# A change to a kernel

A Trainium2 kernel in raw Bass. Each change is traced through the code before it is run; then its result is given, and at the end why.

## The inputs

From the reference program:

~~~python
kernel_name = 'mk_decoder_preln_d1_seqx_r4_5aa9d0'
~~~

The reference program's inputs, by name, type and shape:

~~~text
x: float32 [8, 100, 256]
ctx_1024: float32 [8, 361, 256]
L0_attn_Wq: float32 [256, 256]
L0_attn_bq: float32 [256]
L0_attn_Wk: float32 [256, 256]
L0_attn_bk: float32 [256]
L0_attn_Wv: float32 [256, 256]
L0_attn_bv: float32 [256]
L0_attn_Wo: float32 [256, 256]
L0_attn_bo: float32 [256]
L0_attn_token_positions: int32 [512]
L0_xattn_W: float32 [256, 256]
L0_xattn_b: float32 [256]
L0_ffn_Wg: float32 [256, 8]
L0_ffn_W1: float32 [8, 256, 512]
L0_ffn_W2: float32 [8, 512, 256]
~~~

## The kernel

This version passes the check below. Parts that the changes do not touch are left out, as marked.

~~~python
import concourse.bass as bass
from concourse import mybir
from concourse.alu_op_type import AluOpType as ALU
from contextlib import ExitStack
B, S, D = 8, 100, 256
ROW = D + 2
H, DK = 16, 16
M = 361
E, F = 8, 512
KC = D // 128
FC = F // 128
MC = [128, 128, M - 256]
CAP = B * S // E
EPS = 1e-5
QKW = 2 * D
STACK = 64 + 3 * DK
VW = DK + 1
ROUNDS = (CAP + 7) // 8
SLOT = 128
NT = (B * S + E * (SLOT - 1)) // SLOT
NL = (B * S + SLOT - 1) // SLOT
R16 = 0
RA, RB = 64, 72
RSP = 80
RTOT, RLOW = 144, 208
RCW = 272
def decoder_layer(nc, x, ctx_t, ctx_n, wqkv_t, wo_t, biases, rope, w_x, b_x, wg, w1, w2,
                  ident, causal, router_const, tie_order, before, steps, out):
    fp32, bf16, fp16 = mybir.dt.float32, mybir.dt.bfloat16, mybir.dt.float16
    ACT = mybir.ActivationFunctionType
    AX = mybir.AxisListType
    stack = ExitStack()
    with stack:
        def sb(name, shape, dt=fp32):
            return stack.enter_context(nc.sbuf_tensor(name, shape, dt))
        def pb(name, shape):
            return stack.enter_context(nc.psum_tensor(name, shape, fp32))
        def sem(name):
            return stack.enter_context(nc.semaphore(name))
        xs = sb("xs", [S, B, ROW])
# ... lines 41 to 43 left out
        bias = sb("bias", [S, 4 * D])
# ... lines 45 to 87 left out
        smax = sb("smax", [S, 4, 4])
        big = sb("big", [S, 2 * H * S])
        sm = big[:, 0:H * S].rearrange("p (i h s) -> p i h s", i=4, h=4)
# ... lines 91 to 157 left out
        def pair(width, dt=fp32):
            words = width * (1 if dt is fp32 else 2) // (1 if dt is fp32 else 4)
            tiles = []
            for _ in range(2):
                at = taken[0]
                taken[0] += words
                tiles.append(old_ctx[:, at:at + words] if dt is fp32 else old_ctx[:, at:at + words].bitcast(dt))
            return tiles
# ... lines 166 to 171 left out
        x_sorted = nc.dram_tensor("x_sorted", (NT * SLOT, D), fp32)[:]
        r_sorted = nc.dram_tensor("r_sorted", (NT * SLOT, ROW), fp32)[:]
        out_rows = out.rearrange("b s d -> (b s) d")
        scores = pb("scores", [128, 4, 512])
        bank = [scores[:, i, :] for i in range(4)] + [pb(f"bank{i}", [128, 512])[:] for i in range(4, 8)]
        ld = {n: sem("ld_" + n) for n in
              ("x0", "x", "ident", "wqkv", "rope", "bias", "mask", "wo", "wx", "ctx", "rc")}
# ... lines 179 to 185 left out
        z_ready, zT_made, zT_kept = sem("z_ready"), sem("zT_made"), sem("zT_kept")
        qk_made, v_made, v_kept = sem("qk_made"), sem("v_made"), sem("v_kept")
        rope_step, rope_made, qk_ready = sem("rope_step"), sem("rope_made"), sem("qk_ready")
        xb_ready = sem("xb_ready")
        hi_ready, lo_ready = sem("hi_ready"), sem("lo_ready")
        qkT_made, qkT_kept = sem("qkT_made"), sem("qkT_kept")
        v_step, v_ready = sem("v_step"), sem("v_ready")
        s_made, smax_made, sm_made, p_ready = sem("s_made"), sem("smax_made"), sem("sm_made"), sem("p_ready")
        pT_made, ph_kept, pT_kept, av_made = (sem(n) for n in ("pT_made", "ph_kept", "pT_kept", "av_made"))
        rec_made, o_ready = sem("rec_made"), sem("o_ready")
        oT_made, oT_kept = sem("oT_made"), sem("oT_kept")
        y_made, x1_ready = sem("y_made"), sem("x1_ready")
# ... lines 198 to 220 left out
        def pipeline(eng, last_lag, body):
            def at(i):
                return lambda lag: (i - lag) if 0 <= i - lag < B else None
            for i in range(last_lag + 1):
                body(at(i))
            with eng.Fori(last_lag + 1, B) as i:
                body(lambda lag: i - lag if lag else i)
            for i in range(B, B + last_lag):
                body(at(i))
        def tile_pipeline(eng, step, three_experts=lambda t: [None] * 3):
            def peeled(i, first_tile, e):
                a, b, c = [i - lag if 0 <= i - lag < NT else None for lag in range(3)]
                step(a, b, c, i % 2, [None if t is None else e[t - first_tile] for t in (b, c)])
# ... lines 234 to 243 left out
        def every_second(eng, s, tile, k, past=0):
            n = (16 * (tile // 2 + 1 - past)) if isinstance(tile, int) else (tile - k) * 8 + 16 * (1 - past)
            at_least(eng, s[k], n)
        def at_least(eng, s, value, most=None):
            if isinstance(value, int):
                if most is not None:
                    value = min(value, most)
                if value <= 0:
                    return
            eng.wait_ge(s, value)
        def inverse_deviation(pool, k, b, done):
            pool.wait_ge(mv_made[k], b + 1)
            nc.gpsimd.tensor_add(veps[k][:], mv[k][:, 1:2], eps[:]).then_inc(veps_made[k], 1)
            pool.wait_ge(veps_made[k], b + 1)
            at_least(pool, done, b)
            nc.gpsimd.tensor_tensor(rstd[k][:], veps[k][:], mhalf[:], ALU.pow).then_inc(rstd_made[k], 1)
        def first(b):
            return isinstance(b, int) and b == 0
        def pT_bank(g):
            return bank[5 - g % 2][0:S, 0:4 * S].rearrange("p (h s) -> p h s", h=4)
        def qkT_bank(k):
            return bank[5 - k].bitcast(fp16)[:, 0:H // 2 * S].rearrange("p (j s) -> p j s", j=H // 2)
        def head(n):
            return 2 * (n % (H // 2)) + n // (H // 2)
        block = stack.enter_context(nc.Block())
        @block.sync
        def _(sp):
            sp.dma_start(xs[:, 0, 0:D], x[0]).then_inc(ld["x0"], 16)
            sp.dma_start(idf[:], ident).then_inc(ld["ident"], 16)
            sp.dma_start(wqkv[:], wqkv_t).then_inc(ld["wqkv"], 16)
            sp.dma_start(bias[:], biases.partition_broadcast(S)).then_inc(ld["bias"], 16)
            sp.dma_start(rope_sb[:], rope).then_inc(ld["rope"], 16)
            sp.dma_start(caus, causal).then_inc(ld["mask"], 16)
            sp.dma_start(xs[:, 1:, 0:D], x[1:].rearrange("b s d -> s b d")).then_inc(ld["x"], 16)
            sp.dma_start(wo[:], wo_t).then_inc(ld["wo"], 16)
            sp.dma_start(wx[:], w_x).then_inc(ld["wx"], 16)
# ... lines 280 to 285 left out
            def weights(e):
                at_least(sp, w_low, 2 * e)
                sp.dma_start(w1_in[:], w1[:, bass.ds(e * KC, KC), :]).then_inc(w_in[0], 16)
                sp.dma_start(w2_in[:], w2[:, bass.ds(e * FC, FC), :]).then_inc(w_in[1], 16)
# ... lines 290 to 301 left out
            def load_x(t, k):
                at_least(sp, xT_made, t - 1)
                sp.dma_start(xg[k], x_sorted[bass.ds(t * SLOT, SLOT), :]).then_inc(xg_loaded[k], 16)
            def load_r(t, k):
                at_least(sp, out_ready, t - 1)
                sp.dma_start(rg[k], r_sorted[bass.ds(t * SLOT, SLOT), :]).then_inc(rg_loaded[k], 16)
# ... lines 308 to 319 left out
            load_r(NT - 1, 1)
        def swapped(ap):
            return ap.rearrange("p (n j) -> p n j", j=2)
        @block.gpsimd
        def _(pool):
            nc.gpsimd.memset(eps[:], EPS).then_inc(pool_set, 1)
            nc.gpsimd.memset(mhalf[:], -0.5).then_inc(pool_set, 1)
            pool.wait_ge(pool_set, 2)
            inverse_deviation(pool, 0, 0, z_ready)
            nc.gpsimd.memset(ones[:], 1.0)
            nc.gpsimd.memset(one_row[:], 1.0).then_inc(pool_set, 1)
            nc.gpsimd.memset(blank[:, 0:D + 1], 0.0).then_inc(pool_set, 1)
            nc.gpsimd.memset(blank[:, D + 1:ROW], float(B * S)).then_inc(pool_set, 1)
            pool.wait_ge(ld["bias"], 16)
            pool.wait_ge(ld["rope"], 16)
            nc.gpsimd.tensor_mul(rb[:], bias[:, 0:QKW], rope_sb[:, 0])
            for j in range(2):
                last = nc.gpsimd.tensor_mul(swapped(rb2)[:, :, j], swapped(bias[:, 0:QKW])[:, :, 1 - j],
                                            swapped(rope_sb[:, 1])[:, :, j])
            last.then_inc(rb_step, 1)
            pool.wait_ge(rb_step, 1)
            nc.gpsimd.tensor_add(rb[:], rb[:], rb2).then_inc(rb_step, 1)
            pool.wait_ge(rb_step, 2)
            def body(on):
                b = on(1)
                if b is not None:
                    pool.wait_ge(rope_made, b + 1)
                    at_least(pool, lo_ready, 2 * b)
                    nc.gpsimd.tensor_add(qk[:], t1[:], rb[:]).then_inc(qk_ready, 1)
                b = on(0)
                if b is not None:
                    if not first(b):
                        inverse_deviation(pool, 0, b, z_ready)
                b = on(1)
                if b is not None:
                    for k in range(2):
                        pool.wait_ge(hi_ready, 2 * b + k + 1)
                        nc.gpsimd.tensor_sub(st[:, k, :, 2 - k, :],
                                             qk[:, k * D:(k + 1) * D].rearrange("p (h d) -> p h d", h=H),
                                             st[:, k, :, 0, :]).then_inc(lo_ready, 1)
                    if first(b):
                        pool.wait_ge(ld["wx"], 48)
                        for c in range(KC):
                            nc.gpsimd.tensor_copy(bxw[:, c], bx[:, c:c + 1].to_broadcast([128, S])
                                                  ).then_inc(pool_set, 1)
                    pool.wait_ge(z_ready, b + 1)
                    nc.gpsimd.tensor_add(xs[:, b, 0:D], xs[:, b, 0:D], bias[:, 3 * D:]).then_inc(xb_ready, 1)
                b = on(2)
                if b is not None:
                    vv = v[:].rearrange("p (h d) -> p h d", h=H)
                    pool.wait_ge(v_step, b + 1)
                    nc.gpsimd.tensor_sub(vl[:, :, 0:DK], vv, vh[:, :, 0:DK]).then_inc(v_ready, 1)
                    for k, (src, high, low) in enumerate(((w1_in, w1h, w1l), (w2_in, w2h, w2l))):
                        pool.wait_ge(w_high, 2 * b + k + 1)
                        nc.gpsimd.tensor_sub(low[:, b], src[:], high[:, b]).then_inc(w_low, 1)
            pipeline(pool, 4, body)
            def body(on):
                b = on(0)
                if b is not None:
                    inverse_deviation(pool, 1, b, z2_ready)
                b = on(3)
                if b is not None:
                    inverse_deviation(pool, 2, b, z3_ready)
                    pool.wait_ge(z3_ready, b + 1)
                    nc.gpsimd.tensor_copy(z3a[:, b, :], z3).then_inc(z3_stored, 1)
            pipeline(pool, 4, body)
            pool.wait_ge(z3_stored, B)
            pool.wait_ge(blanked, 32 * NT)
            pool.wait_ge(pos_ready, 1)
            for b in range(B):
                nc.gpsimd.indirect_dma_start(x_sorted, bass.IndirectOffsetOnAxis(pos[:, b:b + 1], 0),
                                             z3a[:, b, :], None).then_inc(scattered, 16)
            pool.wait_ge(r_ready, 1)
            for b in range(B):
                nc.gpsimd.indirect_dma_start(r_sorted, bass.IndirectOffsetOnAxis(pos[:, b:b + 1], 0),
                                             xs[:, b, :], None).then_inc(r_scattered, 16)
            def store(t, k):
                pool.wait_ge(out_ready, t + 1)
                pool.sem_inc(waited_pool, 1)
                nc.gpsimd.indirect_dma_start(out_rows, bass.IndirectOffsetOnAxis(idx[k][:], 0), res[k], None,
                                             bounds_check=B * S - 1, oob_is_err=False).then_inc(out_done[k], 16)
            with pool.Fori(0, NT - 1, 2) as t:
# ... lines 402 to 406 left out
        def _(act):
# ... lines 408 to 412 left out
            def body(on):
                b = on(1)
                if b is not None:
                    act.wait_ge(zT_made, b + 1)
                    at_least(act, v_made, b)
                    nc.scalar.copy(zT[:].rearrange("p c s -> p (c s)"), bank[6][:, 0:KC * S]).then_inc(zT_kept, 1)
                b = on(2)
                if b is not None:
                    act.wait_ge(qkT_made, b + 1)
                    at_least(act, s_made, b)
                    for k, dst in ((0, sTq[:, :, 0:S]), (1, sTk[:])):
                        nc.scalar.copy(dst[0:STACK], qkT_bank(k)[0:STACK]).then_inc(qkT_kept, 1)
                b = on(4)
                if b is not None:
                    act.wait_ge(oT_made, b + 1)
                    at_least(act, y_made, b)
                    nc.scalar.copy(oT[:].rearrange("p c s -> p (c s)"), bank[4][:, 0:KC * S]).then_inc(oT_kept, 1)
                b = on(3)
                def high_parts(*groups):
                    for g in groups:
                        act.wait_ge(pT_made, 4 * b + g + 1)
                        at_least(act, av_made, 4 * b + g - 1)
                        nc.scalar.copy(ph[:, g % 2, :, 0:S], pT_bank(g)).then_inc(ph_kept, 1)
                if b is not None:
                    high_parts(0, 1)
                b = on(1)
                if b is not None:
                    if first(b):
                        act.wait_ge(pads_set, 6)
                    act.wait_ge(qk_ready, b + 1)
                    at_least(act, qkT_made, b)
                    for k in range(2):
                        nc.scalar.copy(st[:, k, :, 0:2 + k:1 + k, :],
                                       qk[:, k * D:(k + 1) * D].rearrange("p (h o d) -> p h o d", h=H, o=1
                                                                          ).to_broadcast([S, H, 2, DK])
                                       ).then_inc(hi_ready, 1)
                b = on(3)
                if b is not None:
                    high_parts(2, 3)
                b = on(2)
                if b is not None:
                    act.wait_ge(sm_made, b + 1)
                    at_least(act, pT_made, 4 * b)
                    nc.scalar.activation(pr.rearrange("p h s -> p (h s)"),
                                         sm.rearrange("p i h s -> p (i h s)"), ACT.Exp).then_inc(p_ready, 1)
                    act.wait_ge(v_kept, b + 1)
                    at_least(act, av_made, 4 * b)
                    nc.scalar.copy(vh[:, :, 0:DK], v[:].rearrange("p (h d) -> p h d", h=H)).then_inc(v_step, 1)
                    for k, (src, high) in enumerate(((w1_in, w1h), (w2_in, w2h))):
                        act.wait_ge(w_in[k], 16 * (b + 1))
                        nc.scalar.copy(high[:, b], src[:]).then_inc(w_high, 1)
            pipeline(act, 4, body)
            act.wait_ge(v_made, B)
            act.wait_ge(m_kept, 1)
            def body(on):
                b = on(3)
                if b is not None:
                    act.wait_ge(p2T_made, b + 1)
                    at_least(act, al_made, b)
                    nc.scalar.copy(p2T[:, 0:2].rearrange("p c s -> p (c s)"), bank[3][:, 0:2 * S]
                                   ).then_inc(p2T_kept, 1)
                    nc.scalar.copy(p2T[0:MC[2], 2], bank[3][0:MC[2], 2 * S:3 * S]).then_inc(p2T_kept, 1)
                b = on(1)
                if b is not None:
                    act.wait_ge(z2T_made, b + 1)
                    at_least(act, g_made, b)
                    nc.scalar.copy(zT[:].rearrange("p c s -> p (c s)"), bank[0][:, 0:KC * S]).then_inc(z2T_kept, 1)
                b = on(4)
                if b is not None:
                    act.wait_ge(z3T_made, b + 1)
                    at_least(act, lg_made, b)
                    nc.scalar.copy(z3c[:].rearrange("p c s -> p (c s)"), bank[5][:, 0:KC * S]).then_inc(z3T_kept, 1)
                b = on(2)
                if b is not None:
                    act.wait_ge(nb_ready, b + 1)
                    at_least(act, p2T_made, b)
                    at_least(act, r2_made, b)
                    nc.scalar.activation(p2, bank[2][0:S, 0:M], ACT.Exp, bias=nb[:],
                                         accum_out=l2[:]).then_inc(p2_ready, 1)
                b = on(1)
                if b is not None:
                    act.wait_ge(g_made, b + 1)
                    at_least(act, a_made, b)
                    for c in range(KC):
                        nc.scalar.activation(gT[:, c], bank[1][:, c * S:(c + 1) * S], ACT.Identity,
                                             bias=wb[:, c:c + 1]).then_inc(g_kept, 1)
            pipeline(act, 4, body)
            act.wait_ge(route_step, 2)
# ... lines 501 to 512 left out
                    at_least(act, f_made, b - 1)
                    nc.scalar.copy(hh[1 - k], hT[1 - k]).then_inc(hh_made, 1)
            tile_pipeline(act, step)
        @block.vector
        def _(dve):
            def statistics(k, b, done):
                if first(b):
                    dve.wait_ge(ld["x0"], 16)
                else:
                    dve.wait_ge(ld["x"], 16)
                dve.sem_inc(waited, 1)
                nc.vector.bn_stats(stats[k][:], xs[:, b, 0:D]).then_inc(stats_made[k], 1)
                dve.wait_ge(stats_made[k], b + 1)
                at_least(dve, done, b)
                dve.sem_inc(waited, 1)
                nc.vector.bn_aggr(mv[k][:], stats[k][:]).then_inc(mv_made[k], 1)
            def normalised(k, b, zb, done, reader):
                dve.wait_ge(rstd_made[k], b + 1)
                at_least(dve, reader, b)
                nc.vector.tensor_scalar(zb, xs[:, b, 0:D], mv[k][:, 0:1], rstd[k][:],
                                        ALU.subtract, ALU.mult).then_inc(done, 1)
            for t, value in ((st, 0.0), (sTq, 0.0), (vh, 1.0), (vl, 0.0), (ph, 0.0), (pl, 0.0)):
                nc.vector.memset(t[:], value).then_inc(pads_set, 1)
            def body(on):
                b = on(1)
                if b is not None:
                    if first(b):
                        dve.wait_ge(ld["rope"], 16)
                    dve.wait_ge(qk_made, b + 1)
                    at_least(dve, qk_ready, b)
                    q = bank[6][0:S, 0:QKW]
                    nc.vector.tensor_tensor(t1[:], q, rope_sb[:, 0], ALU.mult)
                    for j in range(2):
                        last = nc.vector.tensor_tensor(swapped(t2[:])[:, :, j], swapped(q)[:, :, 1 - j],
                                                       swapped(rope_sb[:, 1])[:, :, j], ALU.mult)
                    last.then_inc(rope_step, 1)
                    dve.wait_ge(rope_step, b + 1)
                    nc.vector.tensor_tensor(t1[:], t1[:], t2[:], ALU.add).then_inc(rope_made, 1)
                b = on(2)
                if b is not None:
                    if first(b):
                        dve.wait_ge(ld["bias"], 16)
                    dve.wait_ge(v_made, b + 1)
                    at_least(dve, v_ready, b)
                    nc.vector.tensor_tensor(v[:], bank[7][0:S, 0:D], bias[:, 2 * D:3 * D],
                                            ALU.add).then_inc(v_kept, 1)
                    dve.wait_ge(s_made, b + 1)
                    sv = scores[0:S, :, 0:4 * S].rearrange("p i (h s) -> p i h s", h=4)
                    nc.vector.tensor_reduce(smax[:], sv, AX.X, ALU.max).then_inc(smax_made, 1)
                    dve.wait_ge(smax_made, b + 1)
                    at_least(dve, p_ready, b)
                    nc.vector.tensor_tensor(sm, sv, smax[:].unsqueeze(3).to_broadcast([S, 4, 4, S]),
                                            ALU.subtract).then_inc(sm_made, 1)
                b = on(3)
                def low_parts(*groups):
                    for g in groups:
                        dve.wait_ge(ph_kept, 4 * b + g + 1)
                        nc.vector.tensor_tensor(pl[:, g % 2, :, 0:S], pT_bank(g), ph[:, g % 2, :, 0:S],
                                                ALU.subtract).then_inc(pT_kept, 1)
                if b is not None:
                    low_parts(0, 1)
                b = on(0)
                if b is not None:
                    statistics(0, b, z_ready)
                b = on(3)
                if b is not None:
                    low_parts(2, 3)
                    dve.wait_ge(av_made, 4 * b + 4)
                    ov = scores[0:S, :, 4 * S:4 * (S + VW)].rearrange("p i (n d) -> p i n d", n=4)
                    nc.vector.reciprocal(rec[:], ov[:, :, :, DK]).then_inc(rec_made, 1)
                    dve.wait_ge(rec_made, b + 1)
                    at_least(dve, oT_made, b)
                    nc.vector.tensor_tensor(o[:].rearrange("p (i n d) -> p i n d", i=4, n=4), ov[:, :, :, 0:DK],
                                            rec[:].unsqueeze(3).to_broadcast([S, 4, 4, DK]),
                                            ALU.mult).then_inc(o_ready, 1)
                b = on(0)
                if b is not None:
                    normalised(0, b, z[:], z_ready, zT_made)
                b = on(4)
                if b is not None:
                    dve.wait_ge(y_made, b + 1)
                    dve.wait_ge(xb_ready, b + 1)
                    nc.vector.tensor_tensor(xs[:, b, 0:D], bank[7][0:S, D:2 * D], xs[:, b, 0:D],
                                            ALU.add).then_inc(x1_ready, 1)
            pipeline(dve, 4, body)
            dve.wait_ge(m_made, 1)
            dve.wait_ge(blanked, 32 * NT)
            for c in range(KC):
                nc.vector.tensor_copy(mx[:, c], bank[c][:, 0:D])
                nc.vector.tensor_copy(wb[:, c:c + 1], bank[c][:, D:D + 1])
            nc.vector.tensor_copy(bb[:], bank[0][0:S, D + 1:D + 2]).then_inc(m_kept, 1)
            def body(on):
                b = on(3)
                if b is not None:
                    dve.wait_ge(p2_ready, b + 1)
                    nc.vector.reciprocal(r2[:], l2[:]).then_inc(r2_made, 1)
                b = on(0)
                if b is not None:
                    dve.wait_ge(x1_ready, b + 1)
                    statistics(1, b, z2_ready)
                b = on(2)
                if b is not None:
                    dve.wait_ge(a_made, b + 1)
                    nc.vector.tensor_reduce(mx1[:], bank[2][0:S, 0:M], AX.X, ALU.max).then_inc(mx_step, 1)
                    dve.wait_ge(c_kept, b + 1)
                    dve.wait_ge(mx_step, 2 * b + 1)
                    nc.vector.tensor_tensor(mc[:], mx1[:], cq[:], ALU.add).then_inc(mx_step, 1)
                    dve.wait_ge(mx_step, 2 * b + 2)
                    at_least(dve, p2_ready, b)
                    nc.vector.tensor_tensor(nb[:], cq[:], mc[:], ALU.subtract).then_inc(nb_ready, 1)
                b = on(0)
                if b is not None:
                    if first(b):
                        dve.wait_ge(zT_made, B)
                    normalised(1, b, z[:], z2_ready, z2T_made)
                b = on(3)
                if b is not None:
                    dve.wait_ge(r2_made, b + 1)
                    dve.wait_ge(al_made, b + 1)
                    nc.vector.scalar_tensor_tensor(xs[:, b, 0:D], bank[4][0:S, 0:D], r2[:], xs[:, b, 0:D],
                                                   ALU.mult, ALU.add).then_inc(x2_ready, 1)
                    dve.wait_ge(x2_ready, b + 1)
                    statistics(2, b, z3_ready)
                    normalised(2, b, z3, z3_ready, z3T_made)
                b = on(4)
                if b is not None:
                    dve.wait_ge(lg_made, b + 1)
                    nc.vector.tensor_copy(lg[:, b, :], bank[6][0:S, 0:E]).then_inc(lg_kept, 1)
                b = on(1)
                if b is not None:
                    dve.wait_ge(g_made, b + 1)
                    dve.wait_ge(g_kept, 2 * b + 2)
                    at_least(dve, nb_ready, b)
                    nc.vector.tensor_tensor(cq[:], bank[1][0:S, 2 * S:2 * S + 1], bb[:], ALU.add).then_inc(c_kept, 1)
            pipeline(dve, 4, body)
            steps = [0]
            def link(ins):
                steps[0] += 1
                ins.then_inc(route_step, 1)
                dve.wait_ge(route_step, steps[0])
            def over_e(ap):
                return ap.unsqueeze(1).to_broadcast([S, E, B])
            by_b = lambda t: t[:].rearrange("p e b -> p b e")
            dve.wait_ge(lg_kept, B)
            link(nc.vector.tensor_reduce(lmax[:], lg[:], AX.X, ALU.max))
            link(nc.vector.tensor_tensor(lgm[:], lg[:], lmax[:].unsqueeze(2).to_broadcast([S, B, E]), ALU.subtract))
            dve.wait_ge(lge_ready, 1)
            link(nc.vector.tensor_reduce(lsum[:], lge[:], AX.X, ALU.add))
            link(nc.vector.reciprocal(lrec[:], lsum[:]))
            nc.vector.tensor_tensor(prob[:], lge[:].rearrange("p b e -> p e b"), over_e(lrec[:]),
# ... lines 663 to 678 left out
            link(nc.vector.tensor_scalar(gt[:], pTr[:], thr[:], None, ALU.is_gt))
            link(nc.vector.tensor_reduce(ngt[:], gt[:], AX.X, ALU.add))
            link(nc.vector.tensor_scalar(eq[:], pTr[:], thr[:], None, ALU.is_equal))
            nc.vector.tensor_tensor_scan(cum[:], ones[:], eq[:], 0.0, ALU.mult, ALU.add).then_inc(to_room, 1)
            dve.wait_ge(to_room, 1)
            dve.wait_ge(room_made, 1)
            link(nc.vector.tensor_scalar(room[:], bank[3][0:64, 2:3], float(CAP), None, ALU.add))
            link(nc.vector.scalar_tensor_tensor(tied[:], cum[:], room[:], eq[:], ALU.is_le, ALU.mult))
            nc.vector.tensor_tensor(sel[:], tied[:], gt[:], ALU.max).then_inc(to_sel, 1)
            dve.wait_ge(sel_made, 1)
            selv = bank[4][0:S, 0:64].rearrange("p (e b) -> p e b", e=E)
            link(nc.vector.tensor_reduce(anyone[:], selv.rearrange("p e b -> p b e"), AX.X, ALU.max))
            link(nc.vector.tensor_scalar(free[:], anyone[:], -1.0, 1.0, ALU.mult, ALU.add))
            link(nc.vector.tensor_tensor(selx[:], selv, over_e(free[:]), ALU.max))
            link(nc.vector.tensor_tensor(ps[:], selx[:], prob[:], ALU.mult))
            link(nc.vector.scalar_tensor_tensor(msk[:], selx[:], -1.0, ps[:], ALU.add, ALU.add))
            link(nc.vector.tensor_reduce(best[:], by_b(msk), AX.X, ALU.max))
            link(nc.vector.tensor_tensor(isb[:], msk[:], over_e(best[:]), ALU.is_equal))
            dve.wait_ge(ld["rc"], 64)
            link(nc.vector.tensor_tensor(wt[:], isb[:], tie[:].unsqueeze(2).to_broadcast([S, E, B]), ALU.mult))
            link(nc.vector.tensor_reduce(wmax[:], by_b(wt), AX.X, ALU.max))
            nc.vector.tensor_tensor(hot[:], wt[:], over_e(wmax[:]), ALU.is_equal).then_inc(hot_ready, 1)
            dve.wait_ge(ranks_made, 1)
            link(nc.vector.tensor_copy(count[:].rearrange("p k e b -> p (k e b)"), bank[5][0:S, 0:2 * E * B]))
            tot = count[:, 1]
            link(nc.vector.tensor_reduce(load_e[:], tot, AX.X, ALU.add))
            link(nc.vector.tensor_tensor(fills[:], load_e[:].unsqueeze(2).to_broadcast([S, E, NL]),
                                         stp[:, 0:NL].unsqueeze(1).to_broadcast([S, E, NL]), ALU.is_gt))
            link(nc.vector.tensor_reduce(tiles_e[:], fills[:], AX.X, ALU.add))
            link(nc.vector.tensor_tensor_scan(end_e[:], one_row[:, 0:E],
                                              tiles_e[:], 0.0, ALU.mult, ALU.add))
            link(nc.vector.tensor_tensor_scan(upto[:].rearrange("p e b -> p (e b)"), one_row[:],
                                              tot.rearrange("p e b -> p (e b)"), 0.0, ALU.mult, ALU.add))
            link(nc.vector.tensor_tensor(past[:], end_e[0:1, :].unsqueeze(1).to_broadcast([1, NT, E]),
                                         stp[0:1, NL:NL + NT].unsqueeze(2).to_broadcast([1, NT, E]), ALU.is_le))
            link(nc.vector.tensor_reduce(eidf[:], past[:], AX.X, ALU.add))
            link(nc.vector.tensor_scalar(eidf[:], eidf[:], float(E - 1), None, ALU.min))
            link(nc.vector.tensor_tensor(upto[:], upto[:], tot, ALU.subtract))
            link(nc.vector.tensor_tensor(shift[:], end_e[:], tiles_e[:], ALU.subtract))
            link(nc.vector.scalar_tensor_tensor(shift[:], shift[:], float(SLOT), upto[:, :, 0], ALU.mult, ALU.subtract))
            link(nc.vector.tensor_tensor(place[:], upto[:], count[:, 0], ALU.add))
            link(nc.vector.tensor_tensor(place[:], place[:], shift[:].unsqueeze(2).to_broadcast([S, E, B]), ALU.add))
            link(nc.vector.tensor_tensor(mine[:], place[:], hot[:], ALU.mult))
            link(nc.vector.tensor_reduce(posf[:], by_b(mine), AX.X, ALU.add))
            nc.vector.tensor_copy(pos[:], posf[:]).then_inc(pos_ready, 1)
            nc.vector.tensor_copy(xs[:, :, D], best[:])
            nc.vector.tensor_copy(xs[:, :, D + 1], bef_sb[:, 2 * S:]).then_inc(r_ready, 1)
            link(nc.vector.scalar_tensor_tensor(code[:], eidf[:, 2:], float(E), eidf[:, 1:NT - 1], ALU.mult, ALU.add))
            nc.vector.scalar_tensor_tensor(codes[:], code[:], float(E), eidf[:, 0:NT - 2], ALU.mult, ALU.add
                                           ).then_inc(eid_ready, 1)
            def step(a, b, c, k, e):
                if a is not None:
                    dve.wait_ge(xh_made, a + 1)
                    nc.vector.tensor_tensor(xl[k].rearrange("p c s -> p (c s)"), bank[0][:, 0:KC * SLOT],
                                            xh[k].rearrange("p c s -> p (c s)"), ALU.subtract).then_inc(xl_made, 1)
                if c is not None:
                    every_second(dve, rg_loaded, c, k)
                    every_second(dve, out_done, c, k, 1)
                    nc.vector.tensor_copy(idx[k][:], rg[k][:, D + 1:ROW])
                    dve.wait_ge(f_made, c + 1)
                    nc.vector.scalar_tensor_tensor(res[k], bank[3][:, 0:D], rg[k][:, D:D + 1], rg[k][:, 0:D],
                                                   ALU.mult, ALU.add).then_inc(out_ready, 1)
                if b is not None:
                    dve.wait_ge(hh_made, b + 1)
                    nc.vector.tensor_tensor(hl[1 - k], hT[1 - k], hh[1 - k], ALU.subtract).then_inc(hl_made, 1)
            tile_pipeline(dve, step)
        @block.tensor
        def _(pe):
            mm = nc.tensor.matmul
            pe.wait_ge(ld["ident"], 16)
            pe.wait_ge(masks_cast, 3)
            def body(on):
                b = on(3)
                def probs_transposed(g):
                    if g >= 2:
                        pe.wait_ge(pT_kept, 4 * b + g - 1)
                    for n in range(4):
                        last = nc.tensor.transpose(pT_bank(g)[:, n, :], pr[:, 4 * g + n, :], idf[0:S, 0:S])
                    last.then_inc(pT_made, 1)
                def heads(g):
                    pe.wait_ge(pT_kept, 4 * b + g + 1)
                    if g == 0:
                        pe.wait_ge(v_ready, b + 1)
                        at_least(pe, sm_made, b + 2, B)
                        at_least(pe, o_ready, b)
                    for n in range(4):
                        h = head(4 * g + n)
                        for p, w in ((ph, vh), (ph, vl), (pl, vh)):
                            last = mm(bank[g][:, 4 * S + n * VW:4 * S + (n + 1) * VW], p[:, g % 2, n, :], w[:, h, :],
                                      start=(p is ph and w is vh), stop=(p is pl))
                    last.then_inc(av_made, 1)
                b = on(2)
                if b is not None:
                    at_least(pe, x1_ready, b - 2)
                    at_least(pe, v_kept, b)
                    for c in range(KC):
                        last = mm(bank[7][0:S, 0:D], zT[:, c], wqkv[:, c, QKW:], start=(c == 0), stop=(c == KC - 1))
                    last.then_inc(v_made, 1)
                b = on(1)
                if b is not None:
                    pe.wait_ge(z_ready, b + 1)
                    at_least(pe, rope_made, b)
                    for c in range(KC):
                        last = nc.tensor.transpose(bank[6][:, c * S:(c + 1) * S], z[:, c * 128:(c + 1) * 128],
                                                   idf[0:S, 0:S])
                    last.then_inc(zT_made, 1)
                b = on(2)
                if b is not None:
                    pe.wait_ge(lo_ready, 2 * b + 2)
                    for k in range(2):
                        for j in range(H // 2):
                            last = nc.tensor.transpose(qkT_bank(k)[0:STACK, j, :],
                                                       st[:, k, 2 * j:2 * j + 2].rearrange("p h n d -> p (h n d)")
                                                       [:, 0:STACK], idh[:])
                    last.then_inc(qkT_made, 1)
                b = on(1)
                if b is not None:
                    if first(b):
                        pe.wait_ge(ld["wqkv"], 16)
                    pe.wait_ge(zT_kept, b + 1)
                    for c in range(KC):
                        last = mm(bank[6][0:S, 0:QKW], zT[:, c], wqkv[:, c, 0:QKW], start=(c == 0), stop=(c == KC - 1))
                    last.then_inc(qk_made, 1)
                b = on(2)
                if b is not None:
                    at_least(pe, sm_made, b)
                    at_least(pe, o_ready, b - 1)
                    for i in range(4):
                        mm(bank[i][:, 0:4 * S], idb[:], causb[:], start=True, stop=False)
                    pe.wait_ge(qkT_kept, 2 * b + 2)
                    for n in range(H):
                        r = slice(64 * (n // 8), 64 * (n // 8) + 3 * DK)
                        last = mm(bank[n // 4][:, n % 4 * S:(n % 4 + 1) * S], sTq[r, n % 8, :], sTk[r, n % 8, :],
                                  start=False, stop=(n % 4 == 3))
                    last.then_inc(s_made, 1)
                b = on(4)
                if b is not None:
                    pe.wait_ge(o_ready, b + 1)
                    for c in range(KC):
                        last = nc.tensor.transpose(bank[4][:, c * S:(c + 1) * S], o[:, c * 128:(c + 1) * 128],
                                                   idf[0:S, 0:S])
                    last.then_inc(oT_made, 1)
                b = on(3)
                if b is not None:
                    pe.wait_ge(p_ready, b + 1)
                    probs_transposed(0)
                    if not first(b):
                        pe.wait_ge(oT_kept, b)
                    probs_transposed(1)
                    heads(0)
                    probs_transposed(2)
                    heads(1)
                    probs_transposed(3)
                    heads(2)
                b = on(4)
                if b is not None:
                    if first(b):
                        pe.wait_ge(ld["wo"], 16)
                    pe.wait_ge(oT_kept, b + 1)
                    at_least(pe, v_kept, b + 3, B)
                    at_least(pe, x1_ready, b)
                    for c in range(KC):
                        last = mm(bank[7][0:S, D:2 * D], oT[:, c], wo[:, c], start=(c == 0), stop=(c == KC - 1))
                    last.then_inc(y_made, 1)
                b = on(3)
                if b is not None:
                    heads(3)
            pipeline(pe, 4, body)
            pe.wait_ge(sm_made, B)
            pe.wait_ge(o_ready, B)
            pe.wait_ge(ld["wx"], 48)
            pe.wait_ge(pool_set, 7)
            for c in range(KC):
                i = slice(128 * c, 128 * c + 128)
                for k in range(KC):
                    mm(bank[c][:, 0:D], wx[:, k, i], wx[:, k, :], start=(k == 0), stop=(k == KC - 1))
                for k in range(KC):
                    mm(bank[c][:, D:D + 1], wx[:, k, i], bx[:, k:k + 1], start=(k == 0), stop=(k == KC - 1))
            for k in range(KC):
                last = mm(bank[0][0:S, D + 1:D + 2], bxw[:, k], bx[:, k:k + 1], start=(k == 0), stop=(k == KC - 1))
            last.then_inc(m_made, 1)
            pe.wait_ge(m_kept, 1)
            pe.wait_ge(ld["ctx"], 64)
            def body(on):
                b = on(3)
                if b is not None:
                    pe.wait_ge(p2_ready, b + 1)
                    at_least(pe, p2T_kept, 2 * b)
                    for c in range(3):
                        last = nc.tensor.transpose(bank[3][0:MC[c], c * S:(c + 1) * S],
                                                   p2[:, c * 128:c * 128 + MC[c]], idf[0:S, 0:S])
                    last.then_inc(p2T_made, 1)
                b = on(1)
                if b is not None:
                    pe.wait_ge(z2_ready, b + 1)
                    at_least(pe, z2T_kept, b)
                    for c in range(KC):
                        last = nc.tensor.transpose(bank[0][:, c * S:(c + 1) * S], z[:, c * 128:(c + 1) * 128],
                                                   idf[0:S, 0:S])
                    last.then_inc(z2T_made, 1)
                b = on(2)
                if b is not None:
                    pe.wait_ge(g_kept, 2 * b + 2)
                    at_least(pe, p2_ready, b)
                    for c in range(KC):
                        last = mm(bank[2][0:S, 0:M], gT[:, c], ctxT[:, b, c, :], start=(c == 0), stop=(c == KC - 1))
                    last.then_inc(a_made, 1)
                b = on(4)
                if b is not None:
                    pe.wait_ge(z3_ready, b + 1)
                    at_least(pe, z3T_kept, b)
                    for c in range(KC):
                        last = nc.tensor.transpose(bank[5][:, c * S:(c + 1) * S], z3[:, c * 128:(c + 1) * 128],
                                                   idf[0:S, 0:S])
                    last.then_inc(z3T_made, 1)
                b = on(3)
                if b is not None:
                    pe.wait_ge(p2T_kept, 2 * b + 2)
                    at_least(pe, x2_ready, b)
                    for c in range(3):
                        last = mm(bank[4][0:S, 0:D], p2T[0:MC[c], c], ctxN[0:MC[c], b, c, :],
                                  start=(c == 0), stop=(c == 2))
                    last.then_inc(al_made, 1)
                b = on(1)
                if b is not None:
                    pe.wait_ge(z2T_kept, b + 1)
                    at_least(pe, g_kept, 2 * b)
                    at_least(pe, c_kept, b)
                    for j in range(KC):
                        for c in range(KC):
                            mm(bank[1][:, j * S:(j + 1) * S], mx[:, c, 128 * j:128 * j + 128], zT[:, c],
                               start=(c == 0), stop=(c == KC - 1))
                    for c in range(KC):
                        last = mm(bank[1][0:S, 2 * S:2 * S + 1], zT[:, c], wb[:, c:c + 1],
                                  start=(c == 0), stop=(c == KC - 1))
                    last.then_inc(g_made, 1)
                b = on(4)
                if b is not None:
                    pe.wait_ge(z3T_kept, b + 1)
                    at_least(pe, lg_kept, b)
                    for c in range(KC):
                        last = mm(bank[6][0:S, 0:E], z3c[:, c], wg_sb[:, c], start=(c == 0), stop=(c == KC - 1))
                    last.then_inc(lg_made, 1)
            pipeline(pe, 4, body)
# ... lines 923 to 927 left out
            for i in range(4):
                last = mm(bank[1][0:16, i * S:(i + 1) * S], rc[:, R16 + 16 * i:R16 + 16 * i + 16], pTr[:],
                          start=True, stop=True)
            last.then_inc(half_made, 1)
            pe.wait_ge(to_top, 1)
            mm(bank[2][0:8, 0:CAP], rc[0:16, RA:RA + 8], top[:, 0:CAP], start=True, stop=True)
            mm(bank[2][0:8, CAP:2 * CAP], rc[0:16, RB:RB + 8], top[:, 0:CAP], start=True, stop=True
               ).then_inc(top_made, 1)
            pe.wait_ge(to_thr, 1)
            mm(bank[3][0:64, 0:1], rc[0:8, RSP:RSP + 64], thr8[:], start=True, stop=True).then_inc(thr_made, 1)
            pe.wait_ge(to_room, 1)
            mm(bank[3][0:64, 2:3], rc[:, RTOT:RTOT + 64], ngt[:], start=True, stop=False)
            mm(bank[3][0:64, 2:3], rc[:, RLOW:RLOW + 64], cum[:, S - 1:S], start=False, stop=True
               ).then_inc(room_made, 1)
            pe.wait_ge(to_sel, 1)
# ... lines 943 to 945 left out
            for k in range(2):
                last = mm(bank[5][0:S, k * E * B:(k + 1) * E * B], bef[:, k], hot[:].rearrange("p e b -> p (e b)"),
                          start=True, stop=True)
            last.then_inc(ranks_made, 1)
            pe.wait_ge(w_low, 2 * E)
            pe.wait_ge(eid_ready, 1)
            def three_experts(t):
                code = pe.value_load(codes[0:1, bass.ds(t, 1)], min_val=0, max_val=E ** 3 - 1)
                return [pe.snap((code >> 3 * n) & (E - 1), min_val=0, max_val=E - 1) for n in range(3)]
            def step(a, b, c, k, e):
# ... lines 956 to 962 left out
                if b is not None:
                    pe.wait_ge(xl_made, b + 1)
                    at_least(pe, h_kept, b)
                    for f in range(FC):
                        for n in range(KC):
                            w = slice(f * 128, f * 128 + 128)
                            for wp, xp in ((w1h, xh), (w1h, xl), (w1l, xh)):
                                last = mm(bank[1][:, f * SLOT:(f + 1) * SLOT], wp[:, e[0], n, w], xp[1 - k][:, n],
                                          start=(n == 0 and wp is w1h and xp is xh),
                                          stop=(n == KC - 1 and wp is w1l))
                    last.then_inc(h_made, 1)
                if c is not None:
                    pe.wait_ge(hl_made, c + 1)
                    at_least(pe, out_ready, c)
                    for f in range(FC):
                        for hp, wp in ((hh, w2h), (hh, w2l), (hl, w2h)):
                            last = mm(bank[3][:, 0:D], hp[k][:, f], wp[:, e[1], f, :],
                                      start=(f == 0 and hp is hh and wp is w2h), stop=(f == FC - 1 and hp is hl))
                    last.then_inc(f_made, 1)
            tile_pipeline(pe, step, three_experts)
def shape_constants():
# ... lines 984 to 988 left out
    sin = np.repeat(np.sin(ang), 2, axis=1) * np.tile([-1.0, 1.0], DK // 2)
# ... lines 990 to 1004 left out
    return {"rope": rope.reshape(S, 2, QKW), "ident": np.eye(128, dtype=np.float32),
            "causal": np.tile(causal, (1, 4)), "router_const": rc,
# ... lines 1007 to 1010 left out
def kernel(**inputs):
# ... lines 1012 to 1015 left out
    def chunks(w):
        return w.reshape(-1, 128, w.shape[-1]).transpose(1, 0, 2)
# ... lines 1018 to 1037 left out
    for name, value in data.items():
        arrays[name + "_dram"] = np.ascontiguousarray(value)
        args.append(nc.dram_tensor(name + "_dram", arrays[name + "_dram"].shape, mybir.dt.float32,
                                   kind="ExternalInput").ap())
    out = nc.dram_tensor("out_dram", (B, S, D), mybir.dt.float32, kind="ExternalOutput").ap()
# ... lines 1043 to 1046 left out
~~~

## The check

Each version is built for the chip and then run in the instruction-level simulator with its race detector on. The run must end, and the outputs must be finite and agree with the reference within bounds. A version can fail by a data race, a semaphore race, a deadlock, NaN or inf, wrong values, a read of memory that it has not written, or a refusal by the build. The simulator fills memory that was never written with NaN and refuses most reads of bytes that still belong to an earlier tile.

## Change 1, to the kernel above

~~~diff
--- before.py
+++ after.py
@@ -346,17 +346,17 @@
                     pool.wait_ge(rope_made, b + 1)
                     at_least(pool, lo_ready, 2 * b)
                     nc.gpsimd.tensor_add(qk[:], t1[:], rb[:]).then_inc(qk_ready, 1)
-                b = on(0)
-                if b is not None:
-                    if not first(b):
-                        inverse_deviation(pool, 0, b, z_ready)
-                b = on(1)
-                if b is not None:
                     for k in range(2):
                         pool.wait_ge(hi_ready, 2 * b + k + 1)
                         nc.gpsimd.tensor_sub(st[:, k, :, 2 - k, :],
                                              qk[:, k * D:(k + 1) * D].rearrange("p (h d) -> p h d", h=H),
                                              st[:, k, :, 0, :]).then_inc(lo_ready, 1)
+                b = on(0)
+                if b is not None:
+                    if not first(b):
+                        inverse_deviation(pool, 0, b, z_ready)
+                b = on(1)
+                if b is not None:
                     if first(b):
                         pool.wait_ge(ld["wx"], 48)
                         for c in range(KC):
@@ -534,6 +534,14 @@
             for t, value in ((st, 0.0), (sTq, 0.0), (vh, 1.0), (vl, 0.0), (ph, 0.0), (pl, 0.0)):
                 nc.vector.memset(t[:], value).then_inc(pads_set, 1)
             def body(on):
+                b = on(2)
+                if b is not None:
+                    if first(b):
+                        dve.wait_ge(ld["bias"], 16)
+                    dve.wait_ge(v_made, b + 1)
+                    at_least(dve, v_ready, b)
+                    nc.vector.tensor_tensor(v[:], bank[7][0:S, 0:D], bias[:, 2 * D:3 * D],
+                                            ALU.add).then_inc(v_kept, 1)
                 b = on(1)
                 if b is not None:
                     if first(b):
@@ -550,19 +558,9 @@
                     nc.vector.tensor_tensor(t1[:], t1[:], t2[:], ALU.add).then_inc(rope_made, 1)
                 b = on(2)
                 if b is not None:
-                    if first(b):
-                        dve.wait_ge(ld["bias"], 16)
-                    dve.wait_ge(v_made, b + 1)
-                    at_least(dve, v_ready, b)
-                    nc.vector.tensor_tensor(v[:], bank[7][0:S, 0:D], bias[:, 2 * D:3 * D],
-                                            ALU.add).then_inc(v_kept, 1)
                     dve.wait_ge(s_made, b + 1)
                     sv = scores[0:S, :, 0:4 * S].rearrange("p i (h s) -> p i h s", h=4)
                     nc.vector.tensor_reduce(smax[:], sv, AX.X, ALU.max).then_inc(smax_made, 1)
-                    dve.wait_ge(smax_made, b + 1)
-                    at_least(dve, p_ready, b)
-                    nc.vector.tensor_tensor(sm, sv, smax[:].unsqueeze(3).to_broadcast([S, 4, 4, S]),
-                                            ALU.subtract).then_inc(sm_made, 1)
                 b = on(3)
                 def low_parts(*groups):
                     for g in groups:
@@ -570,15 +568,24 @@
                         nc.vector.tensor_tensor(pl[:, g % 2, :, 0:S], pT_bank(g), ph[:, g % 2, :, 0:S],
                                                 ALU.subtract).then_inc(pT_kept, 1)
                 if b is not None:
-                    low_parts(0, 1)
-                b = on(0)
-                if b is not None:
-                    statistics(0, b, z_ready)
-                b = on(3)
-                if b is not None:
-                    low_parts(2, 3)
+                    low_parts(0, 1, 2, 3)
+                b = on(4)
+                if b is not None:
+                    dve.wait_ge(y_made, b + 1)
+                    dve.wait_ge(xb_ready, b + 1)
+                    nc.vector.tensor_tensor(xs[:, b, 0:D], bank[7][0:S, D:2 * D], xs[:, b, 0:D],
+                                            ALU.add).then_inc(x1_ready, 1)
+                b = on(2)
+                if b is not None:
+                    sv = scores[0:S, :, 0:4 * S].rearrange("p i (h s) -> p i h s", h=4)
+                    dve.wait_ge(smax_made, b + 1)
+                    at_least(dve, p_ready, b)
+                    nc.vector.tensor_tensor(sm, sv, smax[:].unsqueeze(3).to_broadcast([S, 4, 4, S]),
+                                            ALU.subtract).then_inc(sm_made, 1)
+                b = on(3)
+                if b is not None:
                     dve.wait_ge(av_made, 4 * b + 4)
-                    ov = scores[0:S, :, 4 * S:4 * (S + VW)].rearrange("p i (n d) -> p i n d", n=4)
+                    ov = bank[6][0:S, 0:H * VW].rearrange("p (i n d) -> p i n d", i=4, n=4)
                     nc.vector.reciprocal(rec[:], ov[:, :, :, DK]).then_inc(rec_made, 1)
                     dve.wait_ge(rec_made, b + 1)
                     at_least(dve, oT_made, b)
@@ -587,13 +594,8 @@
                                             ALU.mult).then_inc(o_ready, 1)
                 b = on(0)
                 if b is not None:
+                    statistics(0, b, z_ready)
                     normalised(0, b, z[:], z_ready, zT_made)
-                b = on(4)
-                if b is not None:
-                    dve.wait_ge(y_made, b + 1)
-                    dve.wait_ge(xb_ready, b + 1)
-                    nc.vector.tensor_tensor(xs[:, b, 0:D], bank[7][0:S, D:2 * D], xs[:, b, 0:D],
-                                            ALU.add).then_inc(x1_ready, 1)
             pipeline(dve, 4, body)
             dve.wait_ge(m_made, 1)
             dve.wait_ge(blanked, 32 * NT)
@@ -759,12 +761,12 @@
                     pe.wait_ge(pT_kept, 4 * b + g + 1)
                     if g == 0:
                         pe.wait_ge(v_ready, b + 1)
-                        at_least(pe, sm_made, b + 2, B)
+                        at_least(pe, rope_made, b + 3, B)
                         at_least(pe, o_ready, b)
                     for n in range(4):
                         h = head(4 * g + n)
                         for p, w in ((ph, vh), (ph, vl), (pl, vh)):
-                            last = mm(bank[g][:, 4 * S + n * VW:4 * S + (n + 1) * VW], p[:, g % 2, n, :], w[:, h, :],
+                            last = mm(bank[6][:, (4 * g + n) * VW:(4 * g + n + 1) * VW], p[:, g % 2, n, :], w[:, h, :],
                                       start=(p is ph and w is vh), stop=(p is pl))
                     last.then_inc(av_made, 1)
                 b = on(2)
@@ -778,6 +780,7 @@
                 if b is not None:
                     pe.wait_ge(z_ready, b + 1)
                     at_least(pe, rope_made, b)
+                    at_least(pe, o_ready, b - 2)
                     for c in range(KC):
                         last = nc.tensor.transpose(bank[6][:, c * S:(c + 1) * S], z[:, c * 128:(c + 1) * 128],
                                                    idf[0:S, 0:S])
@@ -802,7 +805,6 @@
                 b = on(2)
                 if b is not None:
                     at_least(pe, sm_made, b)
-                    at_least(pe, o_ready, b - 1)
                     for i in range(4):
                         mm(bank[i][:, 0:4 * S], idb[:], causb[:], start=True, stop=False)
                     pe.wait_ge(qkT_kept, 2 * b + 2)
@@ -825,11 +827,6 @@
                     if not first(b):
                         pe.wait_ge(oT_kept, b)
                     probs_transposed(1)
-                    heads(0)
-                    probs_transposed(2)
-                    heads(1)
-                    probs_transposed(3)
-                    heads(2)
                 b = on(4)
                 if b is not None:
                     if first(b):
@@ -842,6 +839,11 @@
                     last.then_inc(y_made, 1)
                 b = on(3)
                 if b is not None:
+                    heads(0)
+                    probs_transposed(2)
+                    heads(1)
+                    probs_transposed(3)
+                    heads(2)
                     heads(3)
             pipeline(pe, 4, body)
             pe.wait_ge(sm_made, B)
~~~

### Trace

1. Hunks in diff order.
- Pool: the `tensor_sub` into `st` (`hi_ready`, `lo_ready`) moves ahead of `inverse_deviation(pool, 0, b, z_ready)`.
- DVE: the `v` add (bank 7, `v_kept`) moves ahead of the rope block.
- DVE: `sm` leaves the `smax` block and goes after `low_parts(0, 1, 2, 3)` and the `x1` add.
- DVE: `ov` now reads `bank[6][0:S, 0:H * VW]`; `statistics(0, ...)` moves next to `normalised`.
- PE heads: wait `sm_made, b + 2` becomes `rope_made, b + 3`; the output goes to bank 6, columns (4g+n)·17.
- PE z transposes gain `at_least(pe, o_ready, b - 2)`; scores lose `o_ready, b - 1`.
- PE: `heads` and `probs_transposed(2/3)` move behind the Y matmuls.

2. Shapes. H·VW = 16·17 = 272 fp32 columns, 1088 bytes, inside one 2 KiB bank. `(i n d)` with i=4, n=4 gives d=17, and the last head ends at 16·17 = 272. The reciprocal and multiply each read one PSUM tensor at fp32, which VectorE may do. The closures `heads` and `low_parts` read `b` from `body`; each call follows `b = on(3)`, so it has the right value.

3. Do the head groups damage each other's accumulation in bank 6? The Trainium skill's PSUM page says a first matmul clears the written-bits of the whole bank in its quadrants, not the data. Each head's three matmuls run start, middle, stop before the next head starts, at disjoint columns. A finished head keeps its data, and no other group is open: the QK group stopped earlier in PE order. The sums are right.

4. Bank 6 before heads. In trip i, PE writes z transposes (b=i-1), QK (b=i-1), then heads (b=i-3). QK waits `zT_kept, b + 1`, so ACT has read the transposes. DVE then reads `q`; `rope_made` follows `dve.wait_ge(rope_step, b + 1)`. Heads wait for `rope_made` ≥ (i-3)+3 = i, exactly batch i-1 finished. Trip 3: 3. Trip 6: 6. Trip 8: 8. Trips 9 and 10: capped at 8, with no newer QK. That read is closed, bank conflict included.

5. Bank 6 after heads. The next writer is the z transpose of trip i+1, with b=i, waiting for `o_ready` ≥ i-2. Heads of batch i-3 produce `o_ready` = i-2. Trip 4: b=3, value 1, batch 0 read. Trip 8: b=7, value 5, batch 4 read. In trips 9 and 10 there is no transpose, and heads wait `o_ready, b`, 6 and 7. The reciprocal is covered because the multiply waits `rec_made`. Nothing overwrites `ov` early.

6. What did the removed waits protect? `sm_made, b + 2` and `o_ready, b - 1` kept heads and scores apart in banks 0 to 3. Heads no longer write there. Scores keep `at_least(pe, sm_made, b)`, and `sm` waits for `smax_made`, so both reads of the old scores are finished. After the loop, `sm_made, B` and `o_ready, B` precede reuse of banks 0 and 1; bank 6 for `lg` comes later still.

7. Can `smax` of batch b overwrite values that `sm` of batch b-1 is reading on the same engine? The DRAIN is no fence, so a semaphore is needed. DVE waits `s_made, b + 1`; PE made it after `sm_made` ≥ b. Ordered. For `rec`, `av_made, 4 * b + 4` follows the PE wait `o_ready` ≥ b, which still stands.

8. Other buffers touched by the moves.
- `v`: its write waits `v_ready` ≥ b, after ACT's read through `v_step`.
- `t1`, `t2`: the write waits `qk_ready` ≥ b.
- `stats`, `mv`: `normalised` of batch b-1 waited `rstd_made`, which follows `mv_made`; `bn_aggr` waits `z_ready` ≥ b.
- `z`: waits `zT_made` ≥ b.
- `st`: the Pool write follows `hi_ready`, which follows `qkT_made` ≥ b.
- `sm`: waits `p_ready` ≥ b.
- `xs[:, b]`: x1 waits `xb_ready, b + 1`, which follows `z_ready`.

9. `ph`/`pl` with two slots. ACT for group g waits `av_made` ≥ 4b+g-1, meaning group g-2 is consumed; DVE follows on `ph_kept`. Running all four low parts together changes no slot order. Banks 5 and 4: `probs_transposed(2)` waits `pT_kept` 4b+1 and `(3)` waits 4b+2; heads(3) waits 4b+4 before the next trip's qkT. The oT bank 4 write follows `qkT_kept`, and `probs_transposed(1)` follows `oT_kept`.

10. Bank 7. Y in trip i waits `v_kept` ≥ i-1, the V of batch i-2. V in trip i+1 waits `x1_ready` ≥ (i-1)-2 = i-3, the Y of batch i-4. The new DVE order still meets both.

11. Can the new order deadlock? Trip 6 by hand. PE: V4, zT5 (needs `z_ready` 6, `o_ready` 3, both from trip 5), qkT4 (`lo_ready` 10, trip 5). ACT copies zT5; PE makes QK5; ACT copies qkT4; PE makes S4 (`sm_made` 4, trip 5), oT2, pT groups 0 and 1 of batch 3. DVE: v4, rope5, smax4, then low_parts.
Low part 2 needs `ph_kept` 15, so ACT must pass its hi copy: `qk_ready` 6 from Pool, fed by rope5 already issued. ACT also needs `av_made` 13, heads(0). PE reaches it after Y2, which needs `oT_kept` 3, `v_kept` 5 and `x1_ready` 2. `x1_ready` 2 is from trip 5, so the later x1 of batch 2 is not required. Heads(0) needs `rope_made` 6, done, and `v_ready` 4 from trip 5.

12. The rest of trip 6: groups 2 and 3 alternate, DVE does x1 of batch 2, sm4 (`p_ready` 4, trip 5), o3, then statistics 6. Pool passes its subtraction with ACT's `hi_ready` 12, which comes before ACT's groups 2 and 3, then computes rstd 6. Pool's v work waits `v_step` 5, which ACT gives after sm4; heads of batch 3 need only the previous trip's. No cycle.

13. Ends. Trip 0 has only statistics; Pool's rstd 0 was computed before the loop. Trip 1: Pool waits `rope_made` 1, fed by QK0, which needs only `z_ready` 1. Trip 3: heads 0 need `rope_made` 3, QK2 earlier in the same trip. Trip 11: only Y7 and x1 of batch 7 remain, with `v_kept` and `x1_ready` 7 available. All drain.

14. Some declarations and hidden steps are left out; the diff does not touch them. No fault was found. The riskiest new access is the heads' write into bank 6, closed before by `at_least(pe, rope_made, b + 3, B)` and after by `at_least(pe, o_ready, b - 2)`. The forecast is a pass.

Verdict before the run: it passes the check (chance of passing: 91 in 100).

### Result

The version passed the check.

## Why change 1 passed

A near version deadlocked:

~~~text
DeadlockException: Deadlock detected!
simulate(): machine quiescent with 43 timeline(s) still parked — deadlock:
  core 0 I-1039: parked on SemWait { wait: SyncWait { sync_type: semaphore, id: 154, ant_name: Some("ph_kept"), wait_mode: sem_ge_imm, wait_value: Some(3), wait_reg: None }, receive_overhead_ns: 7 }
  core 0 I-1923: parked on SemWait { wait: SyncWait { sync_type: semaphore, id: 155, ant_name: Some("pT_kept"), wait_mode: sem_ge_imm, wait_value: Some(3), wait_reg: None }, receive_overhead_ns: 29 }
~~~

From that version to this one:

~~~diff
--- before.py
+++ after.py
@@ -342,8 +342,4 @@
             pool.wait_ge(rb_step, 2)
             def body(on):
-                b = on(0)
-                if b is not None:
-                    if not first(b):
-                        inverse_deviation(pool, 0, b, z_ready)
                 b = on(1)
                 if b is not None:
@@ -356,4 +352,10 @@
                                              qk[:, k * D:(k + 1) * D].rearrange("p (h d) -> p h d", h=H),
                                              st[:, k, :, 0, :]).then_inc(lo_ready, 1)
+                b = on(0)
+                if b is not None:
+                    if not first(b):
+                        inverse_deviation(pool, 0, b, z_ready)
+                b = on(1)
+                if b is not None:
                     if first(b):
                         pool.wait_ge(ld["wx"], 48)
~~~

The easiest place to break was Pool's order around `inverse_deviation(pool, 0, b, z_ready)`. It waits `mv_made`, but DVE now issues `statistics(0, b, z_ready)` only after `low_parts(0, 1, 2, 3)` and the o multiply. Low parts 2 and 3 need ACT's `high_parts(2, 3)`, which stand behind `act.wait_ge(qk_ready, b + 1)`. This version has Pool issue the `qk` add, which raises `qk_ready`, and the `st` subtraction before that wait, so DVE can reach the statistics.

The near version put the deviation ahead of the add. In trip 3 Pool waits for `mv_made` 4, ACT for `qk_ready` 3 and DVE for `ph_kept` 3 (batch 0, group 2), while `mv_made` 4 lies behind that DVE wait. Ring closed. PE's `heads(2)` waits `pT_kept` 3. The message shows exactly `ph_kept` 3 and `pT_kept` 3. The instructions are likely DVE's and PE's, since it names no engine. The rule comes from the code: each engine waits in its own program order. In the earlier kernel the deviation stood after the `qk` add, and `statistics` stood before `low_parts(2, 3)`, so neither part of this ring was there.

On a chip. No chip run of this version is shown, and a pass in the simulator leaves that open.

The trace in hindsight. The forecast was right. Steps 11 and 12 decided it: they follow ACT's hi copy, `av_made` 13 and `ph_kept` 15, and put "rstd 6" after Pool's subtraction. The ring avoided by that order is not spelled out, and step 14 names bank 6 as riskiest.

False words, all in step 13. "Trip 0 has only statistics": DVE also runs `normalised`, which raises `z_ready` to 1. QK0 "needs only `z_ready` 1": it also waits `zT_kept` 1 and `ld["wqkv"]` 16. "only Y7 and x1 of batch 7 remain": the oT7 transposes and ACT's oT copy remain too. None changes the outcome.

The pass settles, in the simulator, the doubts about bank 6, bank 7 and draining. Most buffer declarations are left out, so that the buffers of steps 8 and 9 do not share storage is not shown in print.

To carry over. When a producer such as the statistics is moved later in one engine's loop, list every engine that waits for it, and check that nothing queued behind that wait is needed for the producer to be reached.
